# A change to a kernel

A Trainium2 kernel in raw Bass. Each change is traced through the code before it is run; then its result is given, and at the end why.

## The reference

~~~python
import numpy as np
import jax
import jax.numpy as jnp
def _softmax(x, axis=-1):
    return jax.nn.softmax(x, axis=axis)
def _gelu(x):
    return jax.nn.gelu(x, approximate=True)
def _silu(x):
    return jax.nn.silu(x)
def _sigmoid(x):
    return jax.nn.sigmoid(x)
def _layernorm(x, axis=-1, eps=1e-05):
    m = jnp.mean(x, axis=axis, keepdims=True)
    v = jnp.var(x, axis=axis, keepdims=True)
    return (x - m) / jnp.sqrt(v + eps)
def _scatter_add(tgt, idx, src, axis=0):
    return tgt.at[idx].add(src)
def _segment_sum(src, seg, n):
    return jax.ops.segment_sum(src, seg, n)
kernel_name = 'mk_gnn_resnorm_d2_gnn_r64_06a3cc'
def setup_inputs(seed: int=0):
    np.random.seed(seed)
    _w = jnp.asarray
    def _rec_inputs():
        import jax
        import jax.numpy as jnp
        _gk = jax.random.key(seed)
        x = -0.0008691 + 1 * jax.random.normal(jax.random.fold_in(_gk, 1), (100000, 128), jnp.float32)
        src = jax.random.randint(jax.random.fold_in(_gk, 2), (25000,), 0, 100000, jnp.int32)
        dst = jnp.minimum((100000 * jax.random.uniform(jax.random.fold_in(_gk, 3), (25000,)) ** 2.0).astype(jnp.int32), 99999)
        _o = jnp.argsort(dst, stable=True)
        src = src[_o]
        dst = dst[_o]
        return (x, src, dst)
    x, src, dst = _rec_inputs()
    def _L0_gnn_setup():
        import jax, jax.numpy as jnp
        import numpy as np
        N_ATOMS = 10000
        N_EDGES = 10000
        IN_F = 128
        OUT_F = 128
        key = jax.random.key(seed)
        k1, k2, k3, k4, k5, k6 = jax.random.split(key, 6)
        atom_features = jax.random.normal(k1, (N_ATOMS, IN_F), dtype=jnp.float32)
        edge_indices = jax.random.randint(k2, (2, N_EDGES), 0, N_ATOMS, dtype=jnp.int64)
        bm_lim = 1.0 / np.sqrt(IN_F * 2)
        bu_lim = 1.0 / np.sqrt(IN_F + OUT_F)
        W_msg = jax.random.uniform(k3, (IN_F * 2, OUT_F), jnp.float32, -bm_lim, bm_lim)
        b_msg = jax.random.uniform(k4, (OUT_F,), jnp.float32, -bm_lim, bm_lim)
        W_upd = jax.random.uniform(k5, (IN_F + OUT_F, OUT_F), jnp.float32, -bu_lim, bu_lim)
        b_upd = jax.random.uniform(k6, (OUT_F,), jnp.float32, -bu_lim, bu_lim)
        return {'atom_features': atom_features, 'edge_indices': edge_indices, 'W_msg': W_msg, 'b_msg': b_msg, 'W_upd': W_upd, 'b_upd': b_upd}
    _L0_gnn_all = _L0_gnn_setup()
    _L0_gnn_in = {k: v for k, v in _L0_gnn_all.items() if k in ('W_msg', 'b_msg', 'W_upd', 'b_upd')}
    del _L0_gnn_all
    def _L1_gnn_setup():
        import jax, jax.numpy as jnp
        import numpy as np
        N = 50000
        E = 25000
        IN = 128
        OUT = 128
        H = 4
        HD = OUT // H
        key = jax.random.key(seed)
        k1, k2, k3, k4, k5 = jax.random.split(key, 5)
        x = jax.random.normal(k1, (N, IN), dtype=jnp.float32)
        edge_index = jax.random.randint(k2, (2, E), 0, N, dtype=jnp.int64)
        W = jax.random.normal(k3, (OUT, IN), dtype=jnp.float32) * (1.0 / np.sqrt(IN))
        att_src = jax.random.normal(k4, (1, H, HD), dtype=jnp.float32) * 0.1
        att_dst = jax.random.normal(k5, (1, H, HD), dtype=jnp.float32) * 0.1
        return {'x': x, 'edge_index': edge_index, 'W': W, 'att_src': att_src, 'att_dst': att_dst}
    _L1_gnn_all = _L1_gnn_setup()
    _L1_gnn_in = {k: v for k, v in _L1_gnn_all.items() if k in ('W', 'att_src', 'att_dst')}
    del _L1_gnn_all
    return {'x': x, 'src': src, 'dst': dst, 'L0_gnn_W_msg': _L0_gnn_in['W_msg'], 'L0_gnn_b_msg': _L0_gnn_in['b_msg'], 'L0_gnn_W_upd': _L0_gnn_in['W_upd'], 'L0_gnn_b_upd': _L0_gnn_in['b_upd'], 'L1_gnn_W': _L1_gnn_in['W'], 'L1_gnn_att_src': _L1_gnn_in['att_src'], 'L1_gnn_att_dst': _L1_gnn_in['att_dst']}
def reference(x, src, dst, L0_gnn_W_msg, L0_gnn_b_msg, L0_gnn_W_upd, L0_gnn_b_upd, L1_gnn_W, L1_gnn_att_src, L1_gnn_att_dst):
    import jax
    import jax.numpy as jnp
    def _L0_gnn_ref(atom_features, edge_indices, W_msg, b_msg, W_upd, b_upd):
        import jax, jax.numpy as jnp
        import numpy as np
        N_ATOMS = 10000
        N_EDGES = 10000
        IN_F = 128
        OUT_F = 128
        src, dst = (edge_indices[0], edge_indices[1])
        edge_in = jnp.concatenate([atom_features[src], atom_features[dst]], axis=-1)
        messages = edge_in @ W_msg + b_msg
        agg = jax.ops.segment_sum(messages, dst, num_segments=atom_features.shape[0])
        upd_in = jnp.concatenate([atom_features, agg], axis=-1)
        return upd_in @ W_upd + b_upd
    def _L1_gnn_ref(x, edge_index, W, att_src, att_dst):
        import jax, jax.numpy as jnp
        import numpy as np
        N = 50000
        E = 25000
        IN = 128
        OUT = 128
        H = 4
        HD = OUT // H
        n = x.shape[0]
        loops = jnp.arange(n, dtype=edge_index.dtype)
        ei = jnp.concatenate([edge_index, jnp.stack([loops, loops])], axis=1)
        src, dst = (ei[0], ei[1])
        h = (x @ W.T).reshape(n, H, HD)
        a_src = jnp.sum(h * att_src, axis=-1)
        a_dst = jnp.sum(h * att_dst, axis=-1)
        alpha = a_src[src] + a_dst[dst]
        alpha = jax.nn.leaky_relu(alpha, negative_slope=0.2)
        m = jax.ops.segment_max(alpha, dst, num_segments=n)
        e = jnp.exp(alpha - m[dst])
        s = jax.ops.segment_sum(e, dst, num_segments=n)
        e = e / s[dst]
        msg = h[src] * (e[:, :, None] + 1.0)
        out = jax.ops.segment_sum(msg, dst, num_segments=n)
        return out.reshape(n, -1)
    edge_index = jnp.stack([src, dst])
    x = _layernorm(x + _L0_gnn_ref(x, edge_index, L0_gnn_W_msg, L0_gnn_b_msg, L0_gnn_W_upd, L0_gnn_b_upd), axis=-1)
    x = _layernorm(x + _L1_gnn_ref(x, edge_index, L1_gnn_W, L1_gnn_att_src, L1_gnn_att_dst), axis=-1)
    return x
_drawn_inputs = setup_inputs
def setup_inputs(seed=0):
    import zlib
    import numpy as np
    out = dict(_drawn_inputs(seed))
    spreads = {}
    factors = {'L0_gnn_b_msg': 8.0, 'L1_gnn_att_dst': 4.43}
    for name, (base, spread) in spreads.items():
        noise = np.random.default_rng([zlib.crc32(name.encode()), seed]).standard_normal(out[name].shape)
        drawn = base * np.exp(spread * noise) if base else spread * noise
        out[name] = jnp.asarray(drawn.astype(out[name].dtype))
    for name, factor in factors.items():
        out[name] = (out[name] * factor).astype(out[name].dtype)
    return out
~~~

## The kernel

This version passes the check below. Parts that the changes do not touch are left out, as marked.

~~~python
from contextlib import ExitStack
import numpy as np
import concourse.bass as bass
from concourse import mybir
F32, BF16, I32 = mybir.dt.float32, mybir.dt.bfloat16, mybir.dt.int32
ALU = mybir.AluOpType
ACT = mybir.ActivationFunctionType
AX = mybir.AxisListType
P = 128
EPS = 1e-5
ROOT_EPS = EPS ** 0.5
SLOPE = 0.2
# ... lines 13 to 21 left out
def build(nc, x, src, dst, w_msg, b_msg, w_upd, b_upd, w_att, att_src, att_dst, out, delta_table, src_rows, node_rows):
    N, D = x.shape
    E = src.shape[0]
    H, HD = att_src.shape[1], att_src.shape[2]
    T = -(-E // P)
    ST = 4
    NV = T // ST
# ... lines 29 to 31 left out
    SUMF = HD // 2
# ... lines 33 to 40 left out
    assert D == P and T == NV * ST and NV == LOOPS * BODY + 1 and N == FULL * GROUP + TAIL * J
    assert NG - C1 == 4 and T * P - E < T
    EDGES_LAST = E - (P - 1) * T
    HA = D + H
# ... lines 45 to 55 left out
    with ExitStack() as ctx:
        def sb(name, shape, dt=F32):
            return ctx.enter_context(nc.sbuf_tensor(name, shape, dt))
# ... lines 59 to 62 left out
        bank = ctx.enter_context(nc.psum_tensor("bank", [P, 8, 512], F32))
        rows = sb("rows", [P, T, D])
        src_i = sb("src_i", [P, T], I32)
        dst_i = sb("dst_i", [P, T], I32)
        dst_read = sb("dst_read", [P, T], I32)
        dst_write = sb("dst_write", [P, T], I32)
        next_first = sb("next_first", [P, 1], I32)
        same = sb("same", [P, T])
        is_last = sb("is_last", [P, T])
        not_last = sb("not_last", [P, T])
        in_first = sb("in_first", [P, T])
        in_tail = sb("in_tail", [P, T])
        deg = sb("deg", [P, T])
        ones_t = sb("ones_t", [P, T])
        ends = sb("ends", [P, 2])
        heads_all = sb("heads_all", [P, 8 * H, T])
        node_a = heads_all[:, 0:2 * H, :]
        edge_a, hA, hB, hC, hD, hE = [heads_all[:, k * H:(k + 1) * H, :] for k in range(2, 8)]
        carry4 = sb("carry4", [P, H])
        carry_row = sb("carry_row", [P, D])
        carry_deg = sb("carry_deg", [P, 1])
        carry_from = sb("carry_from", [P, P])
        back_from = sb("back_from", [P, P])
        ident = sb("ident", [P, P])
        ones_f = sb("ones_f", [P, P])
        ones_b = sb("ones_b", [P, P], BF16)
        w_yz = sb("w_yz", [P, 2 * D])
        w_m1 = sb("w_m1", [P, D])
# ... lines 91 to 97 stand in the diff
        q_z = sb("q_z", [P, 2, 2])
        root_z = sb("root_z", [P, 2, 2])
        s_z = sb("s_z", [P, 2, 2])
        eps_col = sb("eps_col", [P, 2])
        junk = sb("junk", [P, D])
        squares = sb("squares", [P, 2, 2, 2 * D], BF16)
        squares_e = sb("squares_e", [P, ST, D], BF16)
        ring = sb("ring", [P, 4, ST * D])
        e_t = sb("e_t", [P, 2, ST * D])
        delta = sb("delta", [P, 2, ST * D])
        y_src = delta
        y_e = sb("y_e", [P, 2, ST * D])
        ms_e = sb("ms_e", [P, ST])
        root_e = sb("root_e", [P, ST])
        r_e = sb("r_e", [P, ST])
        node = sb("node", [P, 2, ST * D])
        x1_t = sb("x1_t", [P, ST * D])
# ... lines 115 to 146 left out
        carry_made, carry_ready, carry_done = sem("carry_made"), sem("carry_ready"), sem("carry_done")
        dst_landed = sems("dst_landed", 4)
        sums_made, e1_made, et_ready, e2_made = sem("sums_made"), sem("e1_made"), sem("et_ready"), sem("e2_made")
# ... lines 150 to 158 left out
        own_weighted, weighted, summed = sem("own_weighted"), sem("weighted"), sem("summed")
        tail_made, tail_carry = sem("tail_made"), sem("tail_carry")
# ... lines 161 to 167 left out
        XT_BANK, YZ_BANK = 0, 2
        def atleast(eng, s, value):
            if not isinstance(value, int) or value > 0:
# ... lines 171 to 190 left out
        def is_end(v):
            return isinstance(v, int) and v == NV - 1
# ... lines 193 to 195 left out
        def parts_of(g):
            return TAIL if isinstance(g[0], int) and g[0] == NG - 1 else P
        def dense_order(gs):
            return [(g, None if isinstance(g[0], int) and g[0] == 0 else before(g)) for g in gs]
        def fills(v, i, s):
            return v // 2 + 1 if isinstance(v, int) else i * (BODY // 2) + s // 2 + 1
        def weight_features(eng, f):
            r = rows[:, :, f:f + SUMF]
            w = hE[:, f // HD, :].rearrange("p (t u) -> p t u", u=1).to_broadcast([P, T, SUMF])
# ... lines 205 to 208 left out
        def _(sp):
# ... lines 210 to 220 left out
            for a, b in ((0, 112), (112, P - 1)):
                sp.dma_start(src_i[a:b, :], src[a * T:b * T].rearrange("(p t) -> p t", t=T)).then_inc(src_loaded, 16)
                sp.dma_start(dst_i[a:b, :], dst[a * T:b * T].rearrange("(p t) -> p t", t=T)).then_inc(dst_loaded, 16)
            tail_edges = slice((P - 1) * T, E)
            sp.dma_start(src_i[P - 1:P, 0:EDGES_LAST], src[tail_edges].rearrange("(p t) -> p t", p=1)).then_inc(src_loaded, 16)
            sp.dma_start(dst_i[P - 1:P, 0:EDGES_LAST], dst[tail_edges].rearrange("(p t) -> p t", p=1)).then_inc(dst_loaded, 16)
            with nc.allow_non_contiguous_dma(reason="the first destination of each partition"):
                sp.dma_start(next_first[0:P - 1, :], dst[T:P * T - T + 1 + 0:T].rearrange("(p t) -> p t", t=1)
                             ).then_inc(dst_loaded, 16)
            def load_x(g):
                n, u, k = g
                if not isinstance(n, int) or n >= 4:
                    sp.wait_ge(xt_made, n - 3)
                if isinstance(n, int) and n == NG - 1:
                    sp.dma_start(x_in[0:TAIL, k, :], x_tail).then_inc(x_loaded[k], 16)
                elif isinstance(n, int):
# ... lines 237 to 240 left out
            def store_out(g):
                n, u, k = g
                sp.wait_ge(out_ready, 2 * n + 2)
                if isinstance(n, int) and n == NG - 1:
                    sp.dma_start(out_tail, out_st[0:TAIL, k, :]).then_inc(out_stored[k], 16)
                elif isinstance(n, int):
# ... lines 247 to 250 left out
            def ahead(g, by=3):
                n, u, k = g
                if isinstance(n, int) and n + by >= NG:
# ... lines 254 to 261 left out
            def step_a(v, i, s, gs, first):
# ... lines 263 to 265 left out
                if isinstance(v, int) and v < BODY:
                    zero_piece(Z0 - BODY + v)
                elif not isinstance(v, int) and s > 0:
# ... lines 269 to 280 left out
            def step_b(v, i, s, gs, first):
                dense(gs)
                if not first:
# ... lines 284 to 293 left out
            def step_c(v, i, s, gs, first):
# ... lines 295 to 312 left out
        def _(pool):
# ... lines 314 to 317 left out
            pool.memset(ones_b[:, :], 1.0)
# ... lines 319 to 325 left out
            pool.affine_select(out=head_mask, in_=head_mask, compare_op=ALU.is_ge, fill=0.0, base=0,
                               pattern=[[-HD, H]], channel_multiplier=1).then_inc(pool_const, 1)
            pool.wait_ge(pool_const, 6)
            pool.affine_select(out=head_mask, in_=head_mask, compare_op=ALU.is_ge, fill=0.0, base=HD - 1,
                               pattern=[[HD, H]], channel_multiplier=-1).then_inc(pool_const, 1)
# ... lines 331 to 336 left out
            def tile_of(buf, k, j):
                return buf[:, k, j * D:(j + 1) * D]
# ... lines 339 to 382 left out
            for f in range(SUMF, D, SUMF):
# ... lines 384 to 397 left out
        def _(pe):
# ... lines 399 to 408 left out
            pe.matmul(bank[:, 1, 2 * P:3 * P], ones_f[:, :], carry_from[:, :], start=True, stop=True)
# ... lines 410 to 418 left out
            def transpose_x(g):
# ... lines 420 to 423 left out
                for j in range(J):
                    mm = pe.transpose(bank[:, XT_BANK, j * P:j * P + parts], x_in[0:parts, k, j * D:(j + 1) * D],
                                      ident[0:parts, 0:parts])
                mm.then_inc(xt_made, 1)
            def make_yz(g):
                n, u, k = g
                parts = parts_of(g)
                pe.wait_ge(xt_ready, n + 1)
                for half in range(2):
                    atleast(pe, out_ready, 2 * n + half - 1)
                    b = YZ_BANK + half
                    pe.matmul(bank[0:parts, b, :], ones_b[:, 0:parts], bias_yz[:, :], start=True, stop=True)
                    for j in range(2):
                        r = (2 * half + j) * P
                        mm = pe.matmul(bank[0:parts, b, j * 256:j * 256 + 256], x_t[:, k % 2, r:r + parts], w_yz[:, :],
                                       start=False, stop=True, skip_group_check=True)
                    mm.then_inc(yz_made, 1)
            def transpose4(b, buf):
# ... lines 442 to 455 stand in the diff
                transpose4(1, ring[:, s % 4, :]).then_inc(a1_made, 1)
            def a2(v, s):
                pe.wait_ge(at_ready, v + 1)
# ... lines 459 to 469 stand in the diff
                    transpose_x(g)
                a2(v, s)
                if not is_end(v):
                    a1(v + 1, i, s + 1)
                for g, done in dense_order(gs):
                    if done is not None:
                        make_yz(done)
            a1(0, 0, 0)
            over_steps(pe, A0, A_PER, step_a)
            def e1(v, i, s):
                pe.wait_ge(dst_landed[s % 4], 16 * ST * (i + 1 if s < 4 else i + 2))
                if isinstance(v, int) and v == 0:
                    pe.wait_ge(at_ready, NV)
                atleast(pe, et_ready, v)
                transpose4(1, ring[:, s % 4, :]).then_inc(e1_made, 1)
# ... lines 485 to 493 stand in the diff
                transpose4(4, node[:, k, :]).then_inc(e3_made, 1)
# ... lines 495 to 500 stand in the diff
                mm.then_inc(e4_made, 1)
            def step_b(v, i, s, gs, first):
                order = dense_order(gs)
                for g, done in order[0:1]:
                    transpose_x(g)
                    make_yz(done)
                if not first:
                    e3(v - 1, (s + 1) % 2)
                e2(v, s)
                for g, done in order[1:]:
                    transpose_x(g)
                    make_yz(done)
                if not is_end(v):
# ... lines 514 to 525 stand in the diff
            def soft_matmul(count, lhsT, rhs, region):
                pe.wait_ge(soft_dve, count)
                pe.matmul(region, lhsT, rhs, start=True, stop=True).then_inc(soft_pe, 1)
            pe.wait_ge(a_kept, NV)
            soft_matmul(SOFT_BACK1, back_from[:, :], hA[:, :, 0], bank[:, 6, 0:H])
            def c3(v, k):
                pe.wait_ge(y2_made, v + 1)
                atleast(pe, yt_ready, v)
                transpose4(1, y_e[:, k, :]).then_inc(c3_made, 1)
            def c4(v, k):
                pe.wait_ge(yt_ready, v + 1)
                atleast(pe, h2_made, v - 1)
                if isinstance(v, int) and v == 0:
                    pe.wait_ge(soft_dve, SOFT_BACK1 + 1)
                for j in range(ST):
                    mm = pe.matmul(bank[:, 6 - 2 * k + j // 2, (j % 2) * HA:(j % 2 + 1) * HA], e_t[:, k, j * P:(j + 1) * P],
                                   w_ha[:, 0:HA], start=True, stop=True)
                mm.then_inc(c4_made, 1)
            def step_c(v, i, s, gs, first):
                order = dense_order(gs)
                for g, done in order[0:1]:
                    transpose_x(g)
                if not first:
                    c3(v - 1, (s + 1) % 2)
                for g, done in order[0:1]:
                    make_yz(done)
                for g, done in order[1:]:
                    transpose_x(g)
                    make_yz(done)
                if not first:
                    c4(v - 1, (s + 1) % 2)
            over_steps(pe, C0, C_PER, step_c)
            make_yz(LAST_GROUP)
            c3(NV - 1, (NV - 1) % 2)
            c4(NV - 1, (NV - 1) % 2)
            pe.wait_ge(h2_made, NV)
            soft_matmul(SOFT_MAX, ones_f[:, :], rest, bank[:, 1, :])
# ... lines 563 to 570 stand in the diff
                transpose4(s % 2, x_in[:, s % 4, :]).then_inc(d_t_made, 1)
            def d_h(v, s):
                pe.wait_ge(d_t_ready, v + 1)
                atleast(pe, parts_made, v - 1)
                for j in range(ST):
                    c = slice(j * P, (j + 1) * P)
                    mm = pe.matmul(bank[:, 2 + s % 2, c], e_t[:, s % 2, c], w_h[:, :], start=True, stop=True)
                mm.then_inc(d_h_made, 1)
            def total_x1(v, s):
                atleast(pe, fin_made, v - 3)
                pe.matmul(bank[:, 4 + s % 4, :], ident[:, :], x_in[:, s % 4, :], start=True, stop=False)
            def total_terms(v, s):
                pe.wait_ge(parts_made, v + 1)
                b = 4 + s % 4
                pe.matmul(bank[:, b, :], ident[:, :], self_term[:, s % 2, :], start=False, stop=False)
                pe.matmul(bank[:, b, :], ident[:, :], edge_term[:, s % 2, :], start=False, stop=True).then_inc(total_made, 1)
            def step_d(v, i, s, gs, first):
                if not is_end(v):
                    d_transpose(v + 1, i, s + 1)
                total_x1(v, s)
# ... lines 591 to 600 stand in the diff
            def mean_square(out1, in_, squares_to):
                return nc.scalar.activation(squares_to, in_, ACT.Square, scale=float(D) ** -0.5, accum_out=out1)
            def dense_stats(g):
                n, u, k = g
                parts = parts_of(g)
                for half in range(2):
                    act.wait_ge(yz_made, 2 * n + half + 1)
                    for j in range(2):
                        last = mean_square(q_z[0:parts, half, j:j + 1], bank[0:parts, YZ_BANK + half, j * 256:j * 256 + 256],
                                           squares[0:parts, half, j, :])
                    last.then_inc(stats_done, 1)
                    act.wait_ge(stats_done, 2 * n + half + 1)
                    atleast(act, s_made, 2 * n + half - 1)
                    nc.scalar.activation(root_z[0:parts, half, :], q_z[0:parts, half, :], ACT.Sqrt,
                                         bias=eps_col[0:parts, 1:2]).then_inc(root_done, 1)
            def keep_a1(v, k):
                act.wait_ge(a1_made, v + 1)
                atleast(act, a2_made, v - 1)
                nc.scalar.copy(e_t[:, k, :], bank[:, 1, :]).then_inc(at_ready, 1)
# ... lines 620 to 624 left out
            def step_a(v, i, s, gs, first):
# ... lines 626 to 633 left out
            def keep_e1(v, k):
                act.wait_ge(e1_made, v + 1)
                if isinstance(v, int) and v < 2:
                    act.wait_ge(a2_made, NV)
                atleast(act, e2_made, v - 1)
                nc.scalar.copy(e_t[:, k, :], bank[:, 1, :]).then_inc(et_ready, 1)
# ... lines 640 to 643 left out
            def edge_squares(v, k, made, used, done):
# ... lines 645 to 650 left out
                nc.scalar.activation(root_e[:, :], ms_e[:, :], ACT.Sqrt, bias=eps_col[:, 1:2]).then_inc(done, 1)
            def step_b(v, i, s, gs, first):
# ... lines 653 to 655 left out
                if not first:
# ... lines 657 to 665 left out
            def keep_c3(v, k):
                act.wait_ge(c3_made, v + 1)
                atleast(act, c4_made, v - 1)
                nc.scalar.copy(e_t[:, k, :], bank[:, 1, :]).then_inc(yt_ready, 1)
            def step_c(v, i, s, gs, first):
                order = dense_order(gs)
                if not first:
# ... lines 673 to 682 left out
            def d_keep_t(v, s):
                act.wait_ge(d_t_made, v + 1)
                atleast(act, d_h_made, v - 1)
                nc.scalar.copy(e_t[:, s % 2, :], bank[:, s % 2, :]).then_inc(d_t_ready, 1)
            def root(v, s):
                act.wait_ge(mv_made, v + 1)
                atleast(act, rstd_made, v - 1)
                nc.scalar.activation(root_o[:, s % 2, :], mv[:, s % 2, :, 1], ACT.Sqrt, bias=eps_col[:, 0:1]
                                     ).then_inc(root_o_done, 1)
            def finish(v, i, s):
                act.wait_ge(norm_ready, v + 1)
                atleast(act, out_scattered[s % 4], 16 * ST * i)
                for j in range(ST):
                    c = slice(j * D, (j + 1) * D)
                    last = nc.scalar.activation(out_st[:, s % 4, c], bank[:, 4 + s % 4, c], ACT.Identity,
                                                bias=shift[:, s % 2, j:j + 1], scale=rstd[:, s % 2, j:j + 1])
                last.then_inc(fin_made, 1)
# ... lines 700 to 709 stand in the diff
            finish(NV - 2, (NV - 2) // 4, NV - 2)
            root(NV - 1, NV - 1)
            finish(NV - 1, (NV - 1) // 4, NV - 1)
        @block.vector
        def _(dve):
            v_ = nc.vector
            chain = {"setup": 0, "masks": 0, "soft": 0}
            def mask_step(ins):
                chain["masks"] += 1
                ins.then_inc(masks_chain, 1)
                dve.wait_ge(masks_chain, chain["masks"])
            def centre(out_, in_, k):
                mask_step(v_.tensor_reduce(means[:, k:k + 1], in_, AX.X, ALU.add))
                mask_step(v_.tensor_scalar(means[:, k:k + 1], means[:, k:k + 1], 1.0 / D, None, ALU.mult))
                return v_.tensor_scalar(out_, in_, means[:, k:k + 1], None, ALU.subtract)
            def make_masks():
                dve.wait_ge(dst_loaded, 64)
# ... lines 727 to 729 left out
                v_.tensor_tensor(same[:, 1:T], dst_i[:, 1:T], dst_i[:, 0:T - 1], ALU.is_equal)
                v_.tensor_tensor(not_last[:, 0:T - 1], dst_i[:, 0:T - 1], dst_i[:, 1:T], ALU.is_equal)
                v_.tensor_tensor(not_last[:, T - 1:T], dst_i[:, T - 1:T], next_first[:, :], ALU.is_equal)
                v_.tensor_copy(ends[:, 0:1], dst_i[:, 0:1])
                v_.tensor_scalar(dst_read[:, :], dst_i[:, :], float(N - 1), None, ALU.min)
                mask_step(v_.tensor_copy(ends[:, 1:2], dst_i[:, T - 1:T]))
# ... lines 736 to 739 left out
                v_.tensor_scalar(carry_from[:, :], ident[:, :], ends[:, 0:1], None, ALU.mult)
                v_.tensor_scalar(back_from[:, :], ident[:, :], ends[:, 1:2], None, ALU.mult)
                v_.tensor_tensor_scan(deg[:, :], same[:, :], ones_t[:, :], 0.0, ALU.mult, ALU.add).then_inc(masks_made, 1)
                dve.wait_ge(masks_made, 1)
            def make_weights():
# ... lines 745 to 747 left out
                mask_step(v_.tensor_tensor(u_x, u_x, ident[:, :], ALU.add))
                mask_step(centre(w_cx, u_x, 0))
                mask_step(centre(u_a, u_a, 1))
                mask_step(centre(b_rows, b_rows, 2))
# ... lines 752 to 758 left out
                mask_step(v_.tensor_copy(w_h[:, :], bank[:, 0, 3 * P:4 * P]))
                mask_step(v_.scalar_tensor_tensor(w_zy, w_h[:, :], 2.0, ident[:, :], ALU.mult, ALU.add))
                centre(w_zy, w_zy, 3).then_inc(setup_dve, 1)
                dve.wait_ge(setup_dve, 2)
                v_.scalar_tensor_tensor(carry_from[:, :], bank[:, 1, 2 * P:3 * P], ends[:, 1:2], upper, ALU.is_equal, ALU.mult)
                mask_step(v_.tensor_scalar(means[:, 0:1], ends[:, 0:1], 1.0, None, ALU.mult))
                v_.tensor_scalar(tr[3], upper, -1.0, 1.0, ALU.mult, ALU.add)
                mask_step(v_.tensor_scalar(junk[:, :], ident[:, :], -1.0, None, ALU.mult))
                mask_step(v_.tensor_tensor(tr[3], tr[3], junk[:, :], ALU.add))
                v_.scalar_tensor_tensor(back_from[:, :], bank[:, 1, 3 * P:4 * P], ends[:, 0:1], tr[3], ALU.is_equal, ALU.mult
                                        ).then_inc(carry_ready, 1)
                dve.wait_ge(setup_pe, 4)
                v_.tensor_scalar(w_m1[:, :], bank[:, 2, 0:P], ROOT_EPS, None, ALU.mult)
                v_.tensor_scalar(w_yc[:, D:2 * D], bank[:, 2, P:2 * P], ROOT_EPS, None, ALU.mult)
                for w in (w_yz, w_yc):
                    v_.tensor_scalar(w[:, 0:D], w_cx, ROOT_EPS, None, ALU.mult)
                v_.tensor_copy(w_yz[:, D:2 * D], bank[:, 3, 0:P])
                v_.tensor_copy(w_a[:, :], bank[:, 3, 2 * P:2 * P + 2 * H])
                v_.tensor_scalar(part[:, 0:D], b_rows, ROOT_EPS, None, ALU.mult)
                v_.tensor_copy(part[:, D:2 * D], bank[:, 3, P:2 * P])
                mask_step(v_.tensor_scalar(part[:, 2 * D:3 * D], bank[:, 2, 2 * P:3 * P], ROOT_EPS, None, ALU.mult))
                mask_step(v_.tensor_copy(piece, bias_f))
                mask_step(v_.tensor_scalar(acc_b, piece, ident[:, 0:1], None, ALU.mult))
                mask_step(v_.tensor_tensor(bias_rest, bias_f, piece, ALU.subtract))
                mask_step(v_.tensor_copy(piece, bias_rest))
# ... lines 784 to 791 stand in the diff
                last.then_inc(weights_ready, 1)
            def keep_xt(g):
                n, u, k = g
                parts = parts_of(g)
                dve.wait_ge(xt_made, n + 1)
                atleast(dve, yz_made, 2 * n - 2)
                src4 = bank[:, XT_BANK, :].rearrange("p (j r) -> p j r", j=J)[:, :, 0:parts]
                dst4 = x_t[:, k % 2, :].rearrange("p (j r) -> p j r", j=J)[:, :, 0:parts]
                v_.tensor_copy(dst4, src4).then_inc(xt_ready, 1)
            def finish_dense(g):
                n, u, k = g
                parts = parts_of(g)
                atleast(dve, out_stored[k], 16 * u)
                for half in range(2):
                    m = 2 * n + half + 1
                    dve.wait_ge(root_done, m)
                    v_.reciprocal(s_z[0:parts, half, :], root_z[0:parts, half, :]).then_inc(s_made, 1)
                    dve.wait_ge(s_made, m)
                    z2 = bank[0:parts, YZ_BANK + half, :].rearrange("p (j c) -> p j c", j=2)[:, :, D:2 * D]
                    s2 = s_z[0:parts, half, :].rearrange("p (j u) -> p j u", u=1).to_broadcast([parts, 2, D])
                    o2 = out_st[0:parts, k, half * 2 * D:(half + 1) * 2 * D].rearrange("p (j d) -> p j d", j=2)
                    v_.tensor_tensor(o2, z2, s2, ALU.mult).then_inc(out_ready, 1)
            def scan_tile(v, s, j):
                t = v * ST + j
                got = bank[:, 5 + 2 * (s % 2), j * D:(j + 1) * D]
                if isinstance(t, int) and t == 0:
                    v_.tensor_copy(rows[:, 0, :], got).then_inc(scanned, 1)
                    return
                dve.wait_ge(scanned, t)
                v_.scalar_tensor_tensor(rows[:, bass.ds(t, 1), :].rearrange("p a d -> p (a d)"),
                                        rows[:, bass.ds(t - 1, 1), :].rearrange("p a d -> p (a d)"),
                                        same[:, bass.ds(t, 1)], got, ALU.mult, ALU.add).then_inc(scanned, 1)
            def step_a(v, i, s, gs, first):
                order = dense_order(gs)
                for g, done in order:
                    keep_xt(g)
                dve.wait_ge(a2_made, v + 1)
                for j in range(ST):
                    scan_tile(v, s, j)
                for g, done in order:
                    if done is not None:
                        finish_dense(done)
# ... lines 834 to 841 stand in the diff
            def col(buf, t):
                return buf[:, bass.ds(t, 1)]
            def row(t):
                return rows[:, bass.ds(t, 1), :].rearrange("p a d -> p (a d)")
            def make_sums(v, i, s):
                k = s % 2
                atleast(dve, delta_written[k], 16 * ST * (fills(v, i, s) - 1))
                for j in range(ST):
                    t = v * ST + j
                    last = v_.scalar_tensor_tensor(delta[:, k, j * D:(j + 1) * D], carry_row[:, :], col(in_first, t), row(t),
                                                   ALU.mult, ALU.add)
                last.then_inc(sums_made, 1)
            def make_delta(v, s):
                k = s % 2
                dve.wait_ge(sums_made, v + 1)
                dve.wait_ge(e2_made, v + 1)
                for j in range(ST):
                    c = slice(j * D, (j + 1) * D)
                    last = v_.scalar_tensor_tensor(delta[:, k, c], bank[:, 6 + j // 2, (j % 2) * 2 * D + D:(j % 2 + 1) * 2 * D],
                                                   col(deg, v * ST + j), delta[:, k, c], ALU.mult, ALU.add)
# ... lines 862 to 884 left out
            def stored_before(v, i, s):
                return v // 2 if isinstance(v, int) else i * (BODY // 2) + s // 2
            def step_b(v, i, s, gs, first):
                order = dense_order(gs)
                if not first:
# ... lines 890 to 899 left out
                if not first:
# ... lines 901 to 912 left out
            def heads(buf):
                return buf[:, :, :]
            def bc(mask):
                return mask[:, :].rearrange("p (u t) -> p u t", u=1).to_broadcast([P, H, T])
            def back_scan(buf, first_value):
                for h in range(H):
                    last = v_.tensor_tensor_scan(buf[:, h, ::-1], not_last[:, ::-1], buf[:, h, ::-1], 0.0, ALU.mult, ALU.add)
                return last
            def add_carry(buf, mask, op=ALU.add):
                for h in range(H):
                    last = v_.scalar_tensor_tensor(buf[:, h, :], mask[:, :], carry4[:, h:h + 1], buf[:, h, :], ALU.mult, op)
# ... lines 924 to 938 left out
            soft(v_.tensor_tensor(heads(hE), heads(hC), pen_last.rearrange("p (u t) -> p u t", u=1).to_broadcast([P, H, T]),
# ... lines 940 to 950 left out
            def keep_h2(v, k):
                dve.wait_ge(r2_made, v + 1)
                dve.wait_ge(c4_made, v + 1)
                for j in range(ST):
                    b, c0 = 6 - 2 * k + j // 2, (j % 2) * HA
                    v_.tensor_scalar(row(v * ST + j), bank[:, b, c0:c0 + D], r_e[:, j:j + 1], None, ALU.mult)
# ... lines 957 to 975 left out
            def step_c(v, i, s, gs, first):
                order = dense_order(gs)
                third = not isinstance(v, int) or v >= 2
# ... lines 979 to 982 left out
                if not first:
# ... lines 984 to 994 left out
                if not first:
# ... lines 996 to 1008 left out
            for h in range(H):
                last = v_.tensor_scalar(rest[:, h * P:(h + 1) * P], ident[:, :], hB[:, h, T - 1:T], None, ALU.mult)
# ... lines 1011 to 1059 left out
            for f in range(0, D, SUMF):
                if f > 0:
                    dve.wait_ge(weighted, f // SUMF)
                for d in range(f, f + SUMF):
                    last = v_.tensor_tensor_scan(rows[:, :, d], same[:, :], rows[:, :, d], 0.0, ALU.mult, ALU.add)
                last.then_inc(summed, 1)
            dve.wait_ge(tail_made, 1)
            v_.tensor_copy(carry_row[:, :], bank[:, 7, 0:D]).then_inc(tail_carry, 1)
            dve.wait_ge(tail_carry, 1)
            def edge_sum(v, s):
                k = s % 2
                atleast(dve, total_made, v - 1)
                for j in range(ST):
                    t = v * ST + j
                    v_.scalar_tensor_tensor(edge_term[:, k, j * D:(j + 1) * D], carry_row[:, :], col(in_first, t), row(t),
                                            ALU.mult, ALU.add)
            def self_part(v, s):
                k = s % 2
                dve.wait_ge(d_h_made, v + 1)
                hd = bank[:, 2 + k, :].rearrange("p (j h c) -> p j h c", h=H, c=HD)
                w = hC[:, :, bass.ds(v * ST, ST)].rearrange("p h (j u) -> p j h u", u=1).to_broadcast([P, ST, H, HD])
                v_.tensor_tensor(self_term[:, k, :].rearrange("p (j h c) -> p j h c", h=H, c=HD), hd, w, ALU.mult
                                 ).then_inc(parts_made, 1)
            def norms(v, s):
                k = s % 2
                dve.wait_ge(total_made, v + 1)
                atleast(dve, norm_ready, v - 1)
                for j in range(ST):
                    last = v_.bn_stats(bn6[:, k, j, :], bank[:, 4 + s % 4, j * D:(j + 1) * D])
                last.then_inc(stats_made, 1)
                dve.wait_ge(stats_made, v + 1)
                v_.tensor_tensor(mv[:, k, :, 0], bn6[:, k, :, 1], bn6[:, k, :, 4], ALU.add)
                v_.tensor_tensor(cv_sum[:, :], bn6[:, k, :, 2], bn6[:, k, :, 5], ALU.add)
                v_.tensor_tensor(m_diff[:, :], bn6[:, k, :, 1], bn6[:, k, :, 4], ALU.subtract).then_inc(diff_made, 1)
                dve.wait_ge(diff_made, v + 1)
                v_.scalar_tensor_tensor(m_sq[:, :], m_diff[:, :], 0.25, m_diff[:, :], ALU.mult, ALU.mult).then_inc(m_sq_made, 1)
                dve.wait_ge(m_sq_made, v + 1)
                v_.scalar_tensor_tensor(mv[:, k, :, 1], cv_sum[:, :], 1.0 / D, m_sq[:, :], ALU.mult, ALU.add
                                        ).then_inc(mv_made, 1)
            def scales(v, s):
                k = s % 2
                dve.wait_ge(root_o_done, v + 1)
                atleast(dve, fin_made, v - 1)
                v_.reciprocal(rstd[:, k, :], root_o[:, k, :]).then_inc(rstd_made, 1)
                dve.wait_ge(rstd_made, v + 1)
                v_.scalar_tensor_tensor(shift[:, k, :], mv[:, k, :, 0], -0.5, rstd[:, k, :], ALU.mult, ALU.mult
# ... lines 1106 to 1116 stand in the diff
            scales(NV - 1, NV - 1)
_INS = ["x", "src", "dst", "L0_gnn_W_msg", "L0_gnn_b_msg", "L0_gnn_W_upd", "L0_gnn_b_upd", "L1_gnn_W", "L1_gnn_att_src",
        "L1_gnn_att_dst"]
def kernel(**inputs):
    import concourse.bacc as bacc
    from concourse.bass_utils import run_bass_kernel_spmd
    nc = bacc.Bacc("TRN2", target_bir_lowering=False, num_devices=1)
    arrays, args = {}, []
    for name in _INS:
        a = np.ascontiguousarray(inputs[name])
        arrays[f"in_{name}"] = a
        args.append(nc.dram_tensor(f"in_{name}", a.shape, mybir.dt.from_np(a.dtype), kind="ExternalInput").ap())
    n, d = inputs["x"].shape
    tiles = -(-inputs["src"].shape[0] // P)
    out = nc.dram_tensor("out", (n, d), F32, kind="ExternalOutput").ap()
    delta_table = nc.dram_tensor("delta_table", (-(-n // P) * P, d), F32, kind="Internal").ap()
    src_rows = nc.dram_tensor("src_rows", (P, tiles * d), F32, kind="Internal").ap()
# ... lines 1134 to 1137 left out
~~~

## The check

Each version is built for the chip and then run in the instruction-level simulator with its race detector on. The run must end, and the outputs must be finite and agree with the reference within bounds. A version can fail by a data race, a semaphore race, a deadlock, NaN or inf, wrong values, a read of memory that it has not written, or a refusal by the build. The simulator fills memory that was never written with NaN and refuses most reads of bytes that still belong to an earlier tile.

## Change 1, to the kernel above

~~~diff
--- before.py
+++ after.py
@@ -91,7 +91,7 @@
         w_yc = sb("w_yc", [P, 2 * D])
         w_ha = sb("w_ha", [P, D + 2 * H])
         w_h, w_a = w_ha[:, 0:D], w_ha[:, D:D + 2 * H]
-        bias_yz, bias_ym, bias_yc = [sb(name, [P, 4 * D], BF16) for name in ("bias_yz", "bias_ym", "bias_yc")]
+        bias_yz, bias_y, bias_c = [sb(name, [P, 4 * D], BF16) for name in ("bias_yz", "bias_y", "bias_c")]
         x_in = sb("x_in", [P, 4, J * D])
         x_t = sb("x_t", [P, 2, J * D])
         out_st = sb("out_st", [P, 4, J * D])
@@ -442,14 +442,6 @@
                 for j in range(ST):
                     mm = pe.transpose(bank[:, b, j * P:(j + 1) * P], buf[:, j * D:(j + 1) * D], ident[:, :])
                 return mm
-            def product_pairs(b, buf, w, bias):
-                for half in range(2):
-                    pe.matmul(bank[:, b + half, :], ones_b[:, :], bias[:, :], start=True, stop=True)
-                    for j in range(2):
-                        r = (2 * half + j) * P
-                        mm = pe.matmul(bank[:, b + half, j * 2 * D:(j + 1) * 2 * D], buf[:, r:r + P], w[:, :],
-                                       start=False, stop=True, skip_group_check=True)
-                return mm
             def a1(v, i, s):
                 pe.wait_ge(src_landed[s % 4], 16 * ST * (i + 1 if s < 4 else i + 2))
                 atleast(pe, at_ready, v)
@@ -459,11 +451,13 @@
                 atleast(pe, ysrc_made, v - 1)
                 atleast(pe, scanned, v * ST - ST)
                 b = 4 + 2 * (s % 2)
-                pe.matmul(bank[:, b, :], ones_b[:, :], bias_ym[:, :], start=True, stop=True)
+                pe.matmul(bank[:, b, :], ones_b[:, :], bias_y[:, :], start=True, stop=True)
+                pe.matmul(bank[:, b + 1, :], ones_b[:, :], bias_c[:, :], start=True, stop=True)
                 for j in range(ST):
                     c = slice(j * P, (j + 1) * P)
                     pe.matmul(bank[:, b, c], e_t[:, s % 2, c], w_yz[:, 0:D], start=False, stop=True, skip_group_check=True)
-                    mm = pe.matmul(bank[:, b + 1, c], e_t[:, s % 2, c], w_m1[:, :], start=True, stop=True)
+                    mm = pe.matmul(bank[:, b + 1, c], e_t[:, s % 2, c], w_m1[:, :], start=False, stop=True,
+                                   skip_group_check=True)
                 mm.then_inc(a2_made, 1)
             def step_a(v, i, s, gs, first):
                 for g, done in dense_order(gs):
@@ -485,9 +479,12 @@
             def e2(v, s):
                 pe.wait_ge(et_ready, v + 1)
                 atleast(pe, y_made, v)
-                if isinstance(v, int) and v == 0:
-                    pe.wait_ge(carry_done, 1)
-                product_pairs(6, e_t[:, s % 2, :], w_yc, bias_yc).then_inc(e2_made, 1)
+                for j in range(ST):
+                    b, c0 = 6 + j // 2, (j % 2) * 2 * D
+                    pe.matmul(bank[:, b, c0:c0 + 2 * D], e_t[:, s % 2, j * P:(j + 1) * P], w_yc[:, :], start=True, stop=True)
+                    mm = pe.matmul(bank[:, b, c0:c0 + D], ones_b[:, :], bias_y[:, 0:D], start=False, stop=True,
+                                   skip_group_check=True)
+                mm.then_inc(e2_made, 1)
             def e3(v, k):
                 pe.wait_ge(x1_made, v + 1)
                 atleast(pe, x1t_ready, v)
@@ -495,6 +492,8 @@
             def e4(v):
                 pe.wait_ge(x1t_ready, v + 1)
                 atleast(pe, a_kept, v)
+                if isinstance(v, int) and v == 0:
+                    pe.wait_ge(carry_done, 1)
                 for j in range(ST):
                     mm = pe.matmul(bank[:, 5, 2 * H * j:2 * H * (j + 1)], x1_t[:, j * P:(j + 1) * P], w_a[:, :],
                                    start=True, stop=True)
@@ -514,12 +513,12 @@
                     e1(v + 1, i, s + 1)
                 if not first:
                     e4(v - 1)
+            e1(0, 0, 0)
             pe.wait_ge(scanned, T)
             pe.wait_ge(ysrc_made, NV)
             pe.wait_ge(carry_ready, 1)
-            pe.matmul(bank[:, 7, 0:D], carry_from[:, :], rows[:, T - 1, :], start=True, stop=True)
-            pe.matmul(bank[:, 7, D:D + 1], carry_from[:, :], deg[:, T - 1:T], start=True, stop=True).then_inc(carry_made, 1)
-            e1(0, 0, 0)
+            pe.matmul(bank[:, 5, 0:D], carry_from[:, :], rows[:, T - 1, :], start=True, stop=True)
+            pe.matmul(bank[:, 5, D:D + 1], carry_from[:, :], deg[:, T - 1:T], start=True, stop=True).then_inc(carry_made, 1)
             over_steps(pe, B0, B_PER, step_b)
             e3(NV - 1, (NV - 1) % 2)
             e4(NV - 1)
@@ -563,8 +562,10 @@
             soft_matmul(SOFT_BACK2, back_from[:, :], hA[:, :, 0], bank[:, 4, 0:H])
             soft_matmul(SOFT_SUM, carry_from[:, :], hA[:, :, T - 1], bank[:, 5, 0:H])
             soft_matmul(SOFT_BACK3, back_from[:, :], hA[:, :, 0], bank[:, 6, 0:H])
-            pe.wait_ge(summed, H * HD // SUMF)
-            pe.matmul(bank[:, 7, 0:D], carry_from[:, :], rows[:, T - 1, :], start=True, stop=True).then_inc(tail_made, 1)
+            def tail_sums():
+                pe.wait_ge(summed, H * HD // SUMF)
+                pe.matmul(bank[:, 7, 0:D], carry_from[:, :], rows[:, T - 1, :], start=True, stop=True).then_inc(tail_made, 1)
+                pe.wait_ge(tail_carry, 1)
             def d_transpose(v, i, s):
                 pe.wait_ge(node_loaded[s % 4], 16 * (i + 1 if s < 4 else i + 2))
                 atleast(pe, d_t_ready, v - 1)
@@ -591,10 +592,10 @@
                 if not is_end(v):
                     d_h(v + 1, s + 1)
                 total_terms(v, s)
-            pe.wait_ge(tail_carry, 1)
             pe.wait_ge(soft_dve, SOFT_W)
             d_transpose(0, 0, 0)
             d_h(0, 0)
+            tail_sums()
             over_steps(pe, A0, 0, step_d)
         @block.scalar
         def _(act):
@@ -700,10 +701,15 @@
             def step_d(v, i, s, gs, first):
                 if not is_end(v):
                     d_keep_t(v + 1, s + 1)
-                if not isinstance(v, int) or v >= 2:
+                if isinstance(v, int) and v < 3:
+                    if v > 0:
+                        finish(v - 1, 0, v - 1)
+                    if v < 2:
+                        root(v, v)
+                    return
+                if not isinstance(v, int) or v > 3:
                     finish(v - 2, i if s >= 2 else i - 1, s + 2)
-                if not first:
-                    root(v - 1, s + 1)
+                root(v - 1, s + 1)
             act.wait_ge(c4_made, NV)
             d_keep_t(0, 0)
             over_steps(act, A0, 0, step_d)
@@ -784,8 +790,8 @@
                 mask_step(v_.scalar_tensor_tensor(acc_b, piece, ident[:, 1:2], acc_b, ALU.mult, ALU.add))
                 mask_step(v_.tensor_tensor(bias_f, bias_rest, piece, ALU.subtract))
                 mask_step(v_.scalar_tensor_tensor(acc_b, bias_f, ident[:, 2:3], acc_b, ALU.mult, ALU.add))
-                for bias, k in ((bias_yz, 1), (bias_ym, 0), (bias_yc, 2)):
-                    for c, m in ((0, 0), (1, k)):
+                for bias, blocks in ((bias_yz, (0, 1)), (bias_y, (0, 0)), (bias_c, (2, 2))):
+                    for c, m in enumerate(blocks):
                         last = v_.tensor_copy(bias[:, :].rearrange("p (a c) -> p a c", a=2)[:, :, c * D:(c + 1) * D],
                                               acc_b[:, m * D:(m + 1) * D].rearrange("p (u d) -> p u d", u=1
                                                                                     ).to_broadcast([P, 2, D]))
@@ -834,8 +840,8 @@
             make_weights()
             over_steps(dve, A0, A_PER, step_a)
             dve.wait_ge(carry_made, 1)
-            v_.tensor_copy(carry_deg[:, :], bank[:, 7, D:D + 1])
-            mask_step(v_.tensor_copy(carry_row[:, :], bank[:, 7, 0:D]))
+            v_.tensor_copy(carry_deg[:, :], bank[:, 5, D:D + 1])
+            mask_step(v_.tensor_copy(carry_row[:, :], bank[:, 5, 0:D]))
             v_.scalar_tensor_tensor(deg[:, :], in_first[:, :], carry_deg[:, :], deg[:, :], ALU.mult, ALU.add
                                     ).then_inc(carry_done, 1)
             dve.wait_ge(carry_done, 1)
@@ -1106,11 +1112,17 @@
                                         ).then_inc(norm_ready, 1)
             def step_d(v, i, s, gs, first):
                 edge_sum(v, s)
-                if not isinstance(v, int) or v >= 2:
+                if isinstance(v, int) and v < 3:
+                    if v > 0:
+                        scales(v - 1, v - 1)
+                    self_part(v, s)
+                    if v < 2:
+                        norms(v, v)
+                    return
+                if not isinstance(v, int) or v > 3:
                     scales(v - 2, s + 2)
                 self_part(v, s)
-                if not first:
-                    norms(v - 1, s + 3)
+                norms(v - 1, s + 3)
             over_steps(dve, A0, 0, step_d)
             scales(NV - 2, NV - 2)
             norms(NV - 1, NV - 1)
~~~

### Trace

1. The hunks in order.
 - Bias buffers: `bias_ym`, `bias_yc` become `bias_y`, `bias_c`, same [P, 4*D] BF16.
 - PE: `product_pairs` is deleted. In `a2`, banks b and b+1 (4/5 or 6/7) both get a bias with `start=True`; the `w_m1` products become `start=False`.
 - `e2`: product with `start=True`, then `bias_y` on the first D columns, banks 6/7; its `carry_done` wait is gone.
 - `e4`: gains the `carry_done` wait at v==0, bank 5.
 - Before phase B: `e1(0, 0, 0)` moves up; the carry goes from bank 7 to bank 5.
 - Tail: `tail_sums` (bank 7, `summed`, `tail_made`, `tail_carry`) moves after `d_transpose(0)` and `d_h(0)`.
 - Scalar `step_d`: `finish`/`root` reordered for v<4. DVE bias fill: new block table. DVE carry: reads bank 5. DVE `step_d`: `scales`/`norms` reordered.

2. Bias contents. Old fill: yz=(0,1), ym=(0,0), yc=(0,2). New: yz=(0,1), y=(0,0), c=(2,2). All three are copied before `last.then_inc(weights_ready, 1)`, as before. Operands are BF16 with BF16 `ones_b`, written under the new names. No printed line uses the deleted names or `product_pairs`.

3. Is the algebra kept? Before, `make_delta` formed deg*(x_dst*Wc + bias_c) + sums of x_src*w_m1. Now each `got` in bank b+1 holds x_src*w_m1 + bias_c, and `e2` leaves bias_c out. The scan `rows[t] = same*rows[t-1] + got` runs parallel to `deg = same*deg + 1`; t=0 gives one bias and deg 1. Across partitions `carry_row` and `carry_deg` come from the same `carry_from` product and are both added through `in_first`. So each running sum holds exactly deg*bias_c. Scale: `w_m1`, `w_yc[:, D:2*D]` and `part[:, 2*D:3*D]` all carry `ROOT_EPS`. Nodes without an edge get neither version's term. Closed.

4. Written bits in `a2`. Bias covers all 512 columns of b+1 with `start=True`, then four 128-column products at j=0..3 add with `start=False`. Matmuls complete in program order per the Trainium skill's TensorE page. Bank b+1 for v was last read by scans of v-2; `atleast(pe, scanned, v * ST - ST)` means 4(v-1) tiles, which includes them. For v=2 that is 4 tiles, tile 0..3, right.

5. Written bits in `e2`. j=0: start on bank 6 columns 0:256, then the bias adds onto 0:128, whose bits are set. j=1: `start=True` clears bits over the whole bank 6. Does that destroy j=0? The PSUM page of the Trainium skill says bits are cleared, not data, and j=0 has no later accumulation. j=1 then writes 256:512 and its bias adds on 256:384. j=2,3 repeat this in bank 7. All four y blocks get the bias and all four c blocks get none. Closed.

6. Banks at the A/B boundary. Carry now goes to bank 5. Its last readers are even steps' `scan_tile`, covered by `pe.wait_ge(scanned, T)`. DVE reads bank 5 after `carry_made`, then its `mask_step` wait, then `carry_done`. Next writer of bank 5 is `e4(0)`, called in step v=1, with the wait on `carry_done`. Does that test see an int? `v < BODY` under `isinstance(v, int)` in SP's `step_a` shows peeled steps 0..BODY-1. BODY reads as 4: `finish(NV - 2, (NV - 2) // 4, ...)` with i=v//4, and NV = 196/4 = 49 = 12*4+1. So v-1 = 0 is an int and the wait is emitted. `e2(0)` writes banks 6/7: bank 6 was read for y_src, covered by `ysrc_made` NV; bank 7 by scans, covered by T. No carry lives there now, so the removed wait has nothing left to guard. `e3` uses bank 4.

7. `e1(0)` moved up. It writes bank 1, guarded by `at_ready` NV, and reads ring slot 0 after `dst_landed[0]` reaches 64. Can it deadlock, PE waiting for a gather that waits for the carry? The gather needs `dst_read` from `make_masks` and a free ring slot, and the printed lines show no carry dependence; Pool's gather lines (339 to 382) are left out. DVE's scans do not wait for `e1`, so `scanned` T is still reached. `keep_e1(0)` waits for `a2_made` NV, already issued by PE. No printed cycle.

8. Tail. Order is now SOFT_W wait, `d_transpose(0)`, `d_h(0)`, `summed` wait, bank 7 matmul, `tail_carry` wait. Is SOFT_W reached without the tail? DVE's text from the `tail_made` wait to the step loop is all printed and has no soft step, so every soft step lies before it. PE's soft matmuls are also all issued earlier. No cycle. `d_transpose(0)` writes bank 0: `keep_xt` of the last group was awaited by `make_yz(LAST_GROUP)`. `d_h(0)` writes bank 2, read last by `finish_dense` of the last group, earlier in DVE's stream than SOFT_W on the printed structure; the exact call is in left-out lines. e_t slot 0 is rewritten by scalar after `c4_made` NV. Whether scratch views used while the rows are weighted alias e_t stands in left-out lines. Banks 4 to 7 are written by `total_x1` only after `tail_carry`.

9. Scalar `step_d` by hand. v=0: keep 1, root 0. v=1: keep 2, finish 0, root 1. v=2: keep 3, finish 1. v=3: keep 4, root 2. v=4 (i=1,s=0): finish(2,0,2), root 3. v=48: finish 46, root 47; the epilogue does finish 47, root 48, finish 48. Each occurs once, in order. Slot s is v-1 in the short path, correct for bank 4+s%4.

10. DVE by hand. v=0: edge 0, self 0, norms 0. v=1: edge 1, scales 0, self 1, norms 1. v=2: edge 2, scales 1, self 2. v=3: edge 3, self 3, norms(2, 6), 6%4=2. v=4: scales 2, norms 3. Each once.

11. Deadlock in the new prologue? norms 0 needs `total_made` 1: PE needs `d_h(1)`, hence `d_t_ready` 2, and scalar's keep 1 comes before root 0. `total_terms(0)` needs `parts_made` 1, from self 0 before norms 0. root 0 gets `mv_made` 1. v=1: scales 0 needs `root_o_done` 1; norms 1 needs `total_made` 2, hence `d_h(2)`, `d_t_ready` 3, keep 2, which precedes finish 0 and waits only for `d_h_made` 1. finish 0 gets `norm_ready` 1. v=2: keep 3 follows root 1, fed by norms 1; self 2 needs `d_h_made` 3, already issued at PE step 1. v=3: norms 2 needs `total_made` 3, from step 2. PE's step 4 `total_x1` needs `fin_made` 1, had. No cycle.

12. Overwrites there. `cv_sum`, `m_diff`: between norms 0 and norms 1 stands scales 0, whose `root_o_done` wait follows `mv_made` 1; between 1 and 2 stands scales 1; then scales 2. mv slot 0 is rewritten by norms 2 after `norm_ready` 1. root 2 rewrites root_o slot 0 after `rstd_made` 1. scales 2 waits `fin_made` 1. self_term slot 0 at v=2 is behind edge_sum's `total_made` 1. All close.

13. Weighing. No fault is found. The riskiest new access is the carry in bank 5, closed by `pe.wait_ge(scanned, T)` before it and the `carry_done` wait in `e4(0)` after it. What remains is unseen: Pool's gather conditions for the early `e1(0)`, and any scratch alias of e_t during the tail. The forecast is a pass.

Verdict before the run: it passes the check (chance of passing: 88 in 100).

### Result

The version passed the check.

## Why change 1 passed

A near version gave wrong values:

~~~text
output 0 (100000, 128): relative error 2.871e-01 (under 2e-2 is asked for); farthest at (61287, 87): 2.4233431816101074 for -2.17879319190979
~~~

From that version to this one:

~~~diff
--- before.py
+++ after.py
@@ -480,12 +480,9 @@
                 pe.wait_ge(et_ready, v + 1)
                 atleast(pe, y_made, v)
-                for half in range(2):
-                    for j in range(2):
-                        t = (2 * half + j) * P
-                        pe.matmul(bank[:, 6 + half, j * 2 * D:(j + 1) * 2 * D], e_t[:, s % 2, t:t + P], w_yc[:, :],
-                                  start=True, stop=True)
-                    mm = pe.matmul(bank[:, 6 + half, :].rearrange("p (j c) -> p j c", j=2)[:, :, 0:D], ones_b[:, :],
-                                   bias_y[:, 0:2 * D].rearrange("p (j c) -> p j c", j=2),
-                                   start=False, stop=True, skip_group_check=True)
+                for j in range(ST):
+                    b, c0 = 6 + j // 2, (j % 2) * 2 * D
+                    pe.matmul(bank[:, b, c0:c0 + 2 * D], e_t[:, s % 2, j * P:(j + 1) * P], w_yc[:, :], start=True, stop=True)
+                    mm = pe.matmul(bank[:, b, c0:c0 + D], ones_b[:, :], bias_y[:, 0:D], start=False, stop=True,
+                                   skip_group_check=True)
                 mm.then_inc(e2_made, 1)
             def e3(v, k):
~~~

The place that could most easily break is `e2`. Two products, each with `start=True`, share one bank. The Trainium skill's PSUM page gives the deciding rule: `start=True` (`first_mm`) clears the written bits of the whole 2 KiB bank but keeps the data, and a later `start=False` matmul adds where the bit is set and overwrites where it is clear.

In this version each bias matmul follows its own product directly: `pe.matmul(bank[:, b, c0:c0 + D], ones_b[:, :], bias_y[:, 0:D], start=False, ...)`. Columns 0:128 still have their bits set, so the bias is added. The next product clears those bits, but nothing accumulates on these columns again, and their data stays. Columns 256:384 are handled the same way.

The near version issued both products of a bank first, then one bias matmul over both y blocks. The second product's `start=True` had cleared the bits of columns 0:128, so the bias replaced that product. Blocks 0 and 2 of each step kept only the bias as their y part; blocks 1 and 3 were right. The result is finite and wrong, as in `relative error 2.871e-01`. The message names no instruction, but this loop is the only difference between the two versions, so the tie is firm.

Neither version was run on a chip. The page's rule, measured on trn2, gives the same overwrite there.

The trace in hindsight. The forecast was right. Step 5 decided it: it asked whether j=1's `start=True` destroys j=0, and closed on "bits are cleared, not data" together with the absence of a later accumulation on j=0. The near version is the case where that second condition fails. Step 13 ranked the bank 5 carry as the riskiest access and left out step 5's order of matmuls. One detail of step 11 is false: keep 2 does not wait only for `d_h_made` 1, since `act.wait_ge(d_t_made, v + 1)` also makes it wait for `d_t_made` 3. PE's `d_transpose(2)` supplies that at step 1 before `d_h(2)`, so the conclusion of no cycle stands.

Steps 6, 7 and 8 rested partly on left-out lines: the reader of bank 6, the peeling of the loops, Pool's gathers, the last `finish_dense` call and a possible alias of `e_t`. The pass settles these for the simulator only.

To carry over. When a change puts several `start=True` matmuls into one PSUM bank with a `start=False` matmul after them, check for each accumulated column that no other `start=True` to that bank and quadrant comes between its first write and its last addition.
